# A change to a kernel

A Trainium2 kernel in Tile for eight cores. Each change is traced through the code before it is run; then its result is given, and at the end why.

## The inputs

From the reference program:

~~~python
kernel_name = 'mk_xattn_ffn_d1_seqx_r4_4e5ba6'
~~~

The reference program's inputs, by name, type and shape, before any split over the cores:

~~~text
x: bfloat16 [8, 112, 256]
ctx_768: bfloat16 [8, 375, 192]
L0_xattn_Wq: bfloat16 [256, 256]
L0_xattn_bq: bfloat16 [256]
L0_xattn_Wk: bfloat16 [192, 256]
L0_xattn_bk: bfloat16 [256]
L0_xattn_Wv: bfloat16 [192, 256]
L0_xattn_bv: bfloat16 [256]
L0_xattn_Wo: bfloat16 [256, 256]
L0_xattn_bo: bfloat16 [256]
L0_ffn_W_exp: bfloat16 [256, 1024]
L0_ffn_b_exp: bfloat16 [1024]
L0_ffn_up_weights: bfloat16 [10, 512, 2, 2]
L0_ffn_up_bias: bfloat16 [1024]
L0_ffn_down_weights: bfloat16 [10, 512, 2, 2]
L0_ffn_W_con: bfloat16 [1024, 256]
L0_ffn_b_con: bfloat16 [256]
L0_ffn_down_bias: bfloat16 [256]
~~~

## The kernel

This version passes the check below.

~~~python
import numpy as np
import ml_dtypes
import concourse.bass as bass
from concourse import mybir
BF = mybir.dt.bfloat16
F32 = mybir.dt.float32
I32 = mybir.dt.int32
ALU = mybir.AluOpType
ACTF = mybir.ActivationFunctionType
AX = mybir.AxisListType
T, D, S, CK, H, DH = 112, 256, 375, 192, 16, 16
KP, NCH = 125, 3
ALLC = ("core_a", "core_b", "hbm")
def input_shard_spec():
    return {
        "x": (ALLC, None, None),
        "ctx_768": (ALLC, None, None),
        "L0_ffn_W_exp": (None, ALLC),
        "L0_ffn_b_exp": (ALLC,),
        "L0_ffn_W_con": (None, ALLC),
    }
def _consts():
    c = np.zeros((128, 128 + 4 + 254), np.float32)
    c[:, :128] = np.eye(128)
    p = np.arange(128)
    for h in range(4):
        c[:, 128 + h] = (p % 64) // 16 == h
    off = 132
    for s in range(7):
        n = 2 ** (s + 1)
        c[:, off : off + n] = ((p >> s) & 1)[:, None]
        off += n
    return c.astype(ml_dtypes.bfloat16)
def kernel(tc, ins, outs):
    nc = tc.nc
    out = outs[0]
    V, A, G, PE, SP = nc.vector, nc.scalar, nc.gpsimd, nc.tensor, nc.sync
    ctab = nc.inline_tensor(_consts(), name="ctab")
    with (
        tc.sbuf_pool(name="sb", bufs=1) as sb,
        tc.psum_pool(name="ps", bufs=2) as psS,
        tc.psum_pool(name="po", bufs=1) as psO,
        tc.psum_pool(name="pm", bufs=2) as psM,
    ):
        def pm(shape, dt=F32):
            return psM.tile(shape, dt, name="pm")
        x_sb = sb.tile([T, D], BF, name="x_sb")
        ctx_sb = sb.tile([KP, NCH, CK], BF, name="ctx_sb")
        cst = sb.tile([128, 386], BF, name="cst")
        wq = sb.tile([128, 2, D], BF, name="wq")
        wk = sb.tile([96, 2, D], BF, name="wk")
        wv = sb.tile([96, 2, D], BF, name="wv")
        wo = sb.tile([128, 2, D], BF, name="wo")
        bqk = sb.tile([128, 3, 2], BF, name="bqk")
        rows = sb.tile([1, 3, D], BF, name="rows")
        wex = sb.tile([128, 2, 128], BF, name="wex")
        bex = sb.tile([128, 1], BF, name="bex")
        wco = sb.tile([128, 8, 32], BF, name="wco")
        upb = sb.tile([1, 1024], BF, name="upb")
        w789r = sb.tile([24, 512], BF, name="w789r")
        wt = sb.tile([128, 2, 508], BF, name="wt")
        SP.dma_start(out=x_sb[:], in_=ins["x"][0])
        A.dma_start(out=ctx_sb[:], in_=ins["ctx_768"][0].rearrange("(p c) d -> p c d", c=NCH))
        G.dma_start(out=cst[:], in_=ctab[:, :])
        SP.dma_start(out=wk[:], in_=ins["L0_xattn_Wk"].rearrange("(k p) n -> p k n", k=2))
        A.dma_start(out=wq[:], in_=ins["L0_xattn_Wq"].rearrange("(k p) n -> p k n", k=2))
        for i, n in enumerate(("bq", "bk", "bv")):
            SP.dma_start(out=bqk[:, i], in_=ins["L0_xattn_" + n].rearrange("(k p) -> p k", k=2))
        SP.dma_start(out=wv[:], in_=ins["L0_xattn_Wv"].rearrange("(k p) n -> p k n", k=2))
        pid = SP.partition_id()
        ws = (ins["L0_ffn_up_weights"], ins["L0_ffn_down_weights"])
        for m in (1, 0):
            SP.dma_start(out=w789r[12 * m : 12 * m + 12, :], in_=ws[m][7:10].rearrange("s (q p) a b -> (s q) (p a b)", q=4))
        SP.dma_start(out=wco[:], in_=ins["L0_ffn_W_con"].rearrange("(g p) c -> p g c", g=8))
        SP.dma_start(out=wex[:], in_=ins["L0_ffn_W_exp"].rearrange("(k p) n -> p k n", k=2))
        for s in range(6, -1, -1):
            for m in range(2):
                nb, rep, n = 64 >> s, 2 << s, 4 << s
                src = ws[m][s, bass.ds(pid * 64, 64)]
                src = bass.AP(src.tensor, src.offset, [[n, nb], [0, rep], [1, n]])
                d = wt[:, m, n - 4 : 2 * n - 4]
                SP.dma_start(out=d, in_=src)
        SP.dma_start(out=bex[:], in_=ins["L0_ffn_b_exp"].rearrange("(p o) -> p o", o=1))
        SP.dma_start(out=upb[:], in_=ins["L0_ffn_up_bias"].rearrange("(o n) -> o n", o=1))
        SP.dma_start(out=wo[:], in_=ins["L0_xattn_Wo"].rearrange("(k p) n -> p k n", k=2))
        for i, n in enumerate(("L0_xattn_bo", "L0_ffn_b_con", "L0_ffn_down_bias")):
            SP.dma_start(out=rows[:, i], in_=ins[n].rearrange("(o n) -> o n", o=1))
        ident = cst[:, 0:128]
        hmask = cst[:, 128:132]
        bmask = cst[:, 132:386]
        ones = sb.tile([1, 128], BF, name="ones")
        ohot = sb.tile([1, 33], BF, name="ohot")
        vaug = sb.tile([KP, NCH, H, 17], BF, name="vaug")
        G.memset(ones[:], 1.0)
        ones32 = sb.tile([33, 128], BF, name="ones32")
        G.memset(ones32[32:33, :], 1.0)
        G.memset(ohot[:], 0.0)
        G.memset(ohot[:, 32:33], 1.0)
        G.memset(vaug[:, :, :, 16:17], 1.0)
        a2a_s = sb.tile([128, 8, 65], BF, name="a2a_s")
        a2a_r = sb.tile([128, 8, 65], BF, name="a2a_r")
        u_s = sb.tile([33, 1024], BF, name="u_s")
        u_r = sb.tile([128, 2, 1024], BF, name="u_r")
        d_s = sb.tile([128, D], BF, name="d_s")
        d_r = sb.tile([128, 8, D], BF, name="d_r")
        y_s = sb.tile([T, D], BF, name="y_s")
        y_r = sb.tile([T, 8, D], BF, name="y_r")
        pt = pm([128, 4, 24], BF)
        for ab in range(4):
            PE.transpose(pt[:, ab], w789r[:].rearrange("r (p e) -> r p e", e=4)[:, :, ab], ident[:24, :24])
        w789 = sb.tile([128, 4, 24], F32, name="w789")
        V.tensor_copy(w789[:], pt[:])
        def mix(eng, m, st, X, Y, tmp, w):
            if st == 0:
                pat = "p (h l b) c -> p h l b c"
            elif st == 1:
                pat = "p (h b l) c -> p h l b c"
            else:
                pat = "p (b h l) c -> p h l b c"
            Xv = X.rearrange(pat, h=2, l=2)
            Yv = Y.rearrange(pat, h=2, l=2)
            Wq = w789[:, :, 12 * m + 4 * st : 12 * m + 4 * st + 4].rearrange("p e (h l) -> p e h l", h=2)
            for a in range(2):
                tv = tmp[:, :, 0:w].rearrange("p (h l b) c -> p h l b c", h=2, l=2)
                for b in range(2):
                    e = (2 * a + b) if m == 0 else (2 * b + a)
                    wv_ = Wq[:, e].unsqueeze(3).to_broadcast([128, 2, 2, w])
                    eng.tensor_tensor(out=tv[:, :, :, b], in0=Xv[:, :, :, b], in1=wv_, op=ALU.mult)
                eng.tensor_tensor(out=Yv[:, :, :, a], in0=tv[:, :, :, 0], in1=tv[:, :, :, 1], op=ALU.add)
        z1 = sb.tile([128, 8, 32], F32, name="z1")
        z2 = sb.tile([128, 8, 32], F32, name="z2")
        ztmp = sb.tile([128, 8, 32], F32, name="ztmp")
        mix(G, 1, 2, wco[:], z1[:], ztmp[:], 32)
        mix(G, 1, 1, z1[:], z2[:], ztmp[:], 32)
        mix(G, 1, 0, z2[:], a2a_s[:, :, 33:65], ztmp[:], 32)
        fsel = sb.tile([128, 2, 254], BF, name="fsel")
        wtv = wt[:].rearrange("p m (f b) -> p m f b", b=2)
        V.tensor_copy(fsel[:], wtv[:, :, :, 0])
        for m in range(2):
            V.copy_predicated(fsel[:, m], bmask.bitcast(mybir.dt.uint16), wtv[:, m, :, 1])
        ta = sb.tile([128, 2, 64], F32, name="ta")
        tb = sb.tile([128, 2, 64], F32, name="tb")
        mfull = sb.tile([128, 2, 128], BF, name="mfull")
        V.tensor_copy(ta[:, :, 0:2], fsel[:, :, 0:2])
        cur, nxt = ta, tb
        for s in range(1, 7):
            n = 1 << s
            f = fsel[:, :, 2 * n - 2 : 4 * n - 2].rearrange("p m (q a) -> p m a q", a=2)
            dst = mfull if s == 6 else nxt
            o = dst[:, :, 0 : 2 * n].rearrange("p m (a q) -> p m a q", a=2)
            i0 = cur[:, :, 0:n].unsqueeze(2).to_broadcast([128, 2, 2, n])
            V.tensor_tensor(out=o, in0=i0, in1=f, op=ALU.mult)
            cur, nxt = nxt, cur
        pw = pm([128, 2, 128], BF)
        for k in range(2):
            PE.transpose(pw[:, k], wex[:, k], ident)
        wexT = sb.tile([128, 257], BF, name="wexT")
        A.copy(wexT[:, 0:256].rearrange("p (k n) -> p k n", k=2), pw[:])
        G.tensor_copy(wexT[:, 256:257], bex[:])
        pg = pm([128, 257])
        PE.matmul(pg[:], mfull[:, 0], wexT[:], start=True, stop=True)
        V.tensor_copy(a2a_s[:, :, 0:32], pg[:, 0:256].rearrange("p (s n) -> p s n", s=8))
        V.tensor_copy(a2a_s[:, :, 32:33], pg[:, 256:257].unsqueeze(1).to_broadcast([128, 8, 1]))
        pmt = pm([128, 128], BF)
        PE.transpose(pmt[:], mfull[:, 1], ident)
        mdT = sb.tile([128, 128], BF, name="mdT")
        A.copy(mdT[:], pmt[:])
        cctx = tc.collective(
            replica_groups=[list(range(8))],
            shared_outs=[a2a_r[:], u_r[:], d_r[:], y_r[:]],
            sems=5,
        )
        with cctx as cc:
            n = cc.remote_dma_broadcast_einops(a2a_r[:], a2a_s[:], remote_sem=cc.sems[0], rearrange="R p S a -> S p R a")
            cc.wait_inc(cc.sems[0], n, acquire=[a2a_r[:]])
            y1 = sb.tile([128, 8, 33], F32, name="y1")
            y2 = sb.tile([128, 8, 33], F32, name="y2")
            y3 = sb.tile([128, 8, 33], BF, name="y3")
            ytmp = sb.tile([128, 8, 33], F32, name="ytmp")
            mix(V, 0, 0, a2a_r[:, :, 0:33], y1[:], ytmp[:], 33)
            mix(V, 0, 1, y1[:], y2[:], ytmp[:], 33)
            mix(V, 0, 2, y2[:], y3[:], ytmp[:], 33)
            for hh in range(2):
                pu = pm([33, 512])
                PE.matmul(pu[:], ohot[:], upb[:, 512 * hh : 512 * hh + 512], start=True, stop=False)
                for g in range(4):
                    PE.matmul(pu[:, 128 * g : 128 * g + 128], y3[:, 4 * hh + g], ident, start=False, stop=(g == 3))
                V.tensor_copy(u_s[:, 512 * hh : 512 * hh + 512], pu[:])
            pd = pm([128, 256])
            PE.matmul(pd[:], mdT[:], a2a_r[:, :, 33:65], start=True, stop=True)
            V.tensor_copy(d_s[:], pd[:])
            nu = 0
            for k in range(2):
                nu += cc.remote_dma_broadcast_einops(u_r[:, k], u_s[16 * k : 16 * k + 16, :], remote_sem=cc.sems[1 + 3 * k], repeat="R p f -> S (R p) f")
                cc.wait_inc(cc.sems[1 + 3 * k], 16, acquire=[u_r[:, k]])
            n = cc.remote_dma_broadcast_einops(d_r[:], d_s[:], remote_sem=cc.sems[2], repeat="R p f -> S p R f")
            cc.wait_inc(cc.sems[2], n, acquire=[d_r[:]])
            def rsqrt(var, y, name):
                xh = sb.tile([T, 1], F32, name=name + "xh")
                ib = sb.tile([T, 1], I32, name=name + "ib")
                tt = sb.tile([T, 1], F32, name=name + "tt")
                V.tensor_scalar(out=xh[:], in0=var, scalar1=1e-5, scalar2=0.5, op0=ALU.add, op1=ALU.mult)
                V.tensor_single_scalar(out=ib[:], in_=xh[:].bitcast(I32), scalar=1, op=ALU.logical_shift_right)
                V.tensor_scalar(out=y[:].bitcast(I32), in0=ib[:], scalar1=-1.0, scalar2=float(0x5F3759DF - 0x400000), op0=ALU.mult, op1=ALU.add)
                for _ in range(2):
                    V.scalar_tensor_tensor(out=tt[:], in0=y[:], scalar=y[:], in1=xh[:], op0=ALU.mult, op1=ALU.mult)
                    V.tensor_scalar(out=y[:], in0=tt[:], scalar1=-1.5, scalar2=y[:], op0=ALU.add, op1=ALU.mult)
            def lnorm(src, name, perm=False):
                st = sb.tile([T, 6], F32, name=name + "st")
                mv = sb.tile([T, 2], F32, name=name + "mv")
                rs = sb.tile([T, 1], F32, name=name + "rs")
                o = sb.tile([T, D], BF, name=name + "o")
                V.bn_stats(out=st[:], in_=src)
                V.bn_aggr(out=mv[:], in_=st[:])
                rsqrt(mv[:, 1:2], rs, name)
                ov, iv = o[:], src
                if perm:
                    ov = ov.rearrange("t (k r p) -> t r k p", k=2, r=8)
                    iv = iv.rearrange("t (r k p) -> t r k p", r=8, k=2)
                V.tensor_scalar(out=ov, in0=iv, scalar1=mv[:, 0:1], scalar2=rs[:], op0=ALU.subtract, op1=ALU.mult)
                return o
            pc = pm([96, 2, NCH, 128], BF)
            for c in range(NCH):
                for k in range(2):
                    PE.transpose(pc[:, k, c, 0:KP], ctx_sb[:, c, 96 * k : 96 * k + 96], ident[:KP, :KP])
            ctxT = sb.tile([96, 2, KP * NCH], BF, name="ctxT")
            A.copy(ctxT[:].rearrange("p k (c n) -> p k c n", c=NCH), pc[:, :, :, 0:KP])
            xn = lnorm(x_sb[:], "ln1")
            px = pm([128, 2, T], BF)
            for k in range(2):
                PE.transpose(px[:, k], xn[:, 128 * k : 128 * k + 128], ident[:T, :T])
            xnT = sb.tile([128, 2, T], BF, name="xnT")
            V.tensor_copy(xnT[:], px[:])
            kT = sb.tile([128, 2, KP * NCH], BF, name="kT")
            qb = sb.tile([128, 2, 4, T], BF, name="qb")
            bq32 = sb.tile([128, 3, 2], F32, name="bq32")
            G.tensor_copy(bq32[:], bqk[:])
            for g in range(2):
                pk = pm([128, KP * NCH])
                for k in range(2):
                    PE.matmul(pk[:], wk[:, k, 128 * g : 128 * g + 128], ctxT[:, k], start=(k == 0), stop=(k == 1))
                A.activation(kT[:, g], pk[:], ACTF.Identity, bias=bq32[:, 1, g : g + 1])
                pq = pm([128, T])
                for k in range(2):
                    PE.matmul(pq[:], wq[:, k, 128 * g : 128 * g + 128], xnT[:, k], start=(k == 0), stop=(k == 1))
                V.scalar_tensor_tensor(
                    out=qb[:, g],
                    in0=pq[:].unsqueeze(1).to_broadcast([128, 4, T]),
                    scalar=bq32[:, 0, g : g + 1],
                    in1=hmask.unsqueeze(2).to_broadcast([128, 4, T]),
                    op0=ALU.add,
                    op1=ALU.mult,
                )
            for c in range(NCH):
                pv = pm([KP, D])
                for k in range(2):
                    PE.matmul(pv[:], ctxT[:, k, KP * c : KP * c + KP], wv[:, k], start=(k == 0), stop=(k == 1))
                V.tensor_copy(vaug[:, c, :, 0:16], pv[:].rearrange("p (h d) -> p h d", h=H))
            attn = sb.tile([T, H, DH], BF, name="attn")
            rden = sb.tile([T, H], F32, name="rden")
            attnT = sb.tile([128, 2, T], BF, name="attnT")
            for g in range(2):
                po = psO.tile([T, 8, 17], F32, name="po")
                for c in range(NCH):
                    psc = psS.tile([KP, 2, 512], F32, name="psc")
                    for q in range(2):
                        PE.matmul(
                            psc[:, q, 0:448],
                            kT[64 * q : 64 * q + 64, g, KP * c : KP * c + KP],
                            qb[64 * q : 64 * q + 64, g],
                            start=True,
                            stop=True,
                        )
                    pexp = sb.tile([KP, 8, T], BF, name=f"pexp{g}{c}")
                    A.activation(pexp[:].rearrange("p (q h) t -> p q (h t)", q=2), psc[:, :, 0:448], ACTF.Exp, scale=0.25)
                    for h in range(8):
                        PE.matmul(po[:, h], pexp[:, h], vaug[:, c, 8 * g + h], start=(c == 0 and h == 0), stop=(c == 2 and h == 7))
                V.reciprocal(rden[:, 8 * g : 8 * g + 8], po[:, :, 16])
                V.tensor_tensor(
                    out=attn[:, 8 * g : 8 * g + 8],
                    in0=po[:, :, 0:16],
                    in1=rden[:, 8 * g : 8 * g + 8].unsqueeze(2).to_broadcast([T, 8, 16]),
                    op=ALU.mult,
                )
                pa = pm([128, T], BF)
                PE.transpose(pa[:], attn[:, 8 * g : 8 * g + 8].rearrange("p h d -> p (h d)"), ident[:T, :T])
                V.tensor_scalar(out=attnT[:, g], in0=pa[:], scalar1=bq32[:, 2, g : g + 1], scalar2=None, op0=ALU.add)
            px1 = pm([T, D])
            PE.matmul(px1[:], ones[:, 0:T], rows[:, 0], start=True, stop=False)
            for g in range(2):
                PE.matmul(px1[:], attnT[:, g], wo[:, g], start=False, stop=(g == 1))
            x1 = sb.tile([T, D], F32, name="x1")
            V.tensor_tensor(out=x1[:], in0=px1[:], in1=x_sb[:], op=ALU.add)
            xn2 = lnorm(x1[:], "ln2", perm=True)
            px2 = pm([128, 2, T], BF)
            for k in range(2):
                PE.transpose(px2[:, k], xn2[:, 128 * k : 128 * k + 128], ident[:T, :T])
            xn2T = sb.tile([128, 2, T], BF, name="xn2T")
            V.tensor_copy(xn2T[:], px2[:])
            gT = sb.tile([128, 8, T], BF, name="gT")
            for hh in range(2):
                ph = pm([128, 4, T])
                for g in range(4):
                    gg = 4 * hh + g
                    PE.matmul(ph[:, g], u_s[32:33, 128 * gg : 128 * gg + 128], ones32[32:33, 0:T], start=(g == 0), stop=False)
                    for k in range(2):
                        PE.matmul(ph[:, g], u_r[:, k, 128 * gg : 128 * gg + 128], xn2T[:, k], start=False, stop=(g == 3 and k == 1))
                A.activation(gT[:, 4 * hh : 4 * hh + 4], ph[:], ACTF.Gelu)
            py = pm([T, D])
            for i in (1, 2):
                PE.matmul(py[:], ones[:, 0:T], rows[:, i], start=(i == 1), stop=False)
            for g in range(8):
                PE.matmul(py[:], gT[:, g], d_r[:, g], start=False, stop=(g == 7))
            V.tensor_tensor(out=y_s[:], in0=py[:], in1=x1[:], op=ALU.add)
            n = cc.remote_dma_broadcast_einops(y_r[:], y_s[:], remote_sem=cc.sems[3], repeat="R p f -> S p R f")
            cc.wait_inc(cc.sems[3], n, acquire=[y_r[:]])
        SP.dma_start(out=out.rearrange("r p f -> p r f"), in_=y_r[:])
~~~

## The check

Each version is built for the chip and then run in the instruction-level simulator with its race detector on. The run must end, and the outputs must be finite and agree with the reference within bounds. A version can fail by a data race, a semaphore race, a deadlock, NaN or inf, wrong values, a read of memory that it has not written, or a refusal by the build. The simulator fills memory that was never written with NaN and refuses most reads of bytes that still belong to an earlier tile. Tile gives a tile its slot at its first write; tiles of one tag take their slots in the order in which the code first writes them, while other ready work may be reordered; a deadlock over slots is found when the kernel is built.

## Change 1, to the kernel above

~~~diff
--- before.py
+++ after.py
@@ -1,13 +1,11 @@
 import numpy as np
 import ml_dtypes
 import concourse.bass as bass
-from concourse import mybir
+from concourse import masks, mybir
 BF = mybir.dt.bfloat16
 F32 = mybir.dt.float32
-I32 = mybir.dt.int32
 ALU = mybir.AluOpType
 ACTF = mybir.ActivationFunctionType
-AX = mybir.AxisListType
 T, D, S, CK, H, DH = 112, 256, 375, 192, 16, 16
 KP, NCH = 125, 3
 ALLC = ("core_a", "core_b", "hbm")
@@ -17,301 +15,359 @@
         "ctx_768": (ALLC, None, None),
         "L0_ffn_W_exp": (None, ALLC),
         "L0_ffn_b_exp": (ALLC,),
-        "L0_ffn_W_con": (None, ALLC),
     }
-def _consts():
-    c = np.zeros((128, 128 + 4 + 254), np.float32)
-    c[:, :128] = np.eye(128)
-    p = np.arange(128)
-    for h in range(4):
-        c[:, 128 + h] = (p % 64) // 16 == h
-    off = 132
+def _block_consts():
+    c = np.zeros((128, 7 * 128 + 127), np.float32)
+    b, r = np.arange(128)[:, None] // 64, np.arange(128)[:, None] % 64
+    i = np.arange(128)[None, :]
     for s in range(7):
-        n = 2 ** (s + 1)
-        c[:, off : off + n] = ((p >> s) & 1)[:, None]
-        off += n
+        c[:, 128 * s : 128 * s + 128] = ((i >> (s + 1)) == (r >> s)) & (((i >> s) & 1) == b)
+        n = 1 << s
+        c[:, 896 + n - 1 : 896 + 2 * n - 1] = (r % n) == np.arange(n)[None, :]
     return c.astype(ml_dtypes.bfloat16)
+def _sel_consts():
+    c = np.zeros((8, 24, 4, 28), np.float32)
+    for core in range(8):
+        b0, b1, b2 = core & 1, (core >> 1) & 1, core >> 2
+        for m in range(2):
+            for g0 in range(2):
+                c[core, 12 * m + 2 * b2 + b1, 2 * g0 + b0, 14 * m + g0] = 1
+                for g1 in range(2):
+                    c[core, 12 * m + 4 + 2 * b2 + g0, 2 * g1 + b1, 14 * m + 2 + 2 * g1 + g0] = 1
+                    for g2 in range(2):
+                        c[core, 12 * m + 8 + 2 * g1 + g0, 2 * g2 + b2, 14 * m + 6 + 4 * g2 + 2 * g1 + g0] = 1
+    return c.reshape(8 * 24, 112).astype(ml_dtypes.bfloat16)
 def kernel(tc, ins, outs):
     nc = tc.nc
     out = outs[0]
     V, A, G, PE, SP = nc.vector, nc.scalar, nc.gpsimd, nc.tensor, nc.sync
-    ctab = nc.inline_tensor(_consts(), name="ctab")
+    ctab = nc.inline_tensor(_block_consts(), name="ctab")
+    stab = nc.inline_tensor(_sel_consts(), name="stab")
     with (
         tc.sbuf_pool(name="sb", bufs=1) as sb,
         tc.psum_pool(name="ps", bufs=2) as psS,
         tc.psum_pool(name="po", bufs=1) as psO,
         tc.psum_pool(name="pm", bufs=2) as psM,
+        tc.psum_pool(name="pf", bufs=1) as psF,
     ):
         def pm(shape, dt=F32):
             return psM.tile(shape, dt, name="pm")
-        x_sb = sb.tile([T, D], BF, name="x_sb")
-        ctx_sb = sb.tile([KP, NCH, CK], BF, name="ctx_sb")
-        cst = sb.tile([128, 386], BF, name="cst")
-        wq = sb.tile([128, 2, D], BF, name="wq")
-        wk = sb.tile([96, 2, D], BF, name="wk")
-        wv = sb.tile([96, 2, D], BF, name="wv")
-        wo = sb.tile([128, 2, D], BF, name="wo")
-        bqk = sb.tile([128, 3, 2], BF, name="bqk")
-        rows = sb.tile([1, 3, D], BF, name="rows")
-        wex = sb.tile([128, 2, 128], BF, name="wex")
-        bex = sb.tile([128, 1], BF, name="bex")
-        wco = sb.tile([128, 8, 32], BF, name="wco")
-        upb = sb.tile([1, 1024], BF, name="upb")
-        w789r = sb.tile([24, 512], BF, name="w789r")
-        wt = sb.tile([128, 2, 508], BF, name="wt")
-        SP.dma_start(out=x_sb[:], in_=ins["x"][0])
-        A.dma_start(out=ctx_sb[:], in_=ins["ctx_768"][0].rearrange("(p c) d -> p c d", c=NCH))
-        G.dma_start(out=cst[:], in_=ctab[:, :])
+        def pf(shape, dt=F32):
+            return psF.tile(shape, dt, name="pf")
+        def st(shape, dt, name):
+            return sb.tile(shape, dt, name=name)
+        x_sb = st([T, D], BF, "x_sb")
+        ctx_sb = st([KP, NCH, CK], BF, "ctx_sb")
+        cst = st([128, 1023], BF, "cst")
+        sel = st([24, 112], BF, "sel")
+        wq = st([128, 2, D], BF, "wq")
+        wk = st([96, 2, D], BF, "wk")
+        wv = st([96, 2, D], BF, "wv")
+        wo = st([128, 2, D], BF, "wo")
+        bqk = st([128, 3, 2], BF, "bqk")
+        rows = st([1, 3, D], BF, "rows")
+        wex = st([128, 2, 128], BF, "wex")
+        wexT = st([128, 257], BF, "wexT")
+        wco = st([128, 8, D], BF, "wco")
+        upb = st([1, 1024], BF, "upb")
+        w789r = st([24, 512], BF, "w789r")
+        wt = st([128, 2, 7, 4], BF, "wt")
+        ws = (ins["L0_ffn_up_weights"], ins["L0_ffn_down_weights"])
+        def col(i):
+            return ins[i].rearrange("(k p) -> p k", k=2)
+        SP.dma_start(out=ctx_sb[:], in_=ins["ctx_768"][0].rearrange("(p c) d -> p c d", c=NCH))
+        A.dma_start(out=x_sb[:], in_=ins["x"][0])
         SP.dma_start(out=wk[:], in_=ins["L0_xattn_Wk"].rearrange("(k p) n -> p k n", k=2))
         A.dma_start(out=wq[:], in_=ins["L0_xattn_Wq"].rearrange("(k p) n -> p k n", k=2))
-        for i, n in enumerate(("bq", "bk", "bv")):
-            SP.dma_start(out=bqk[:, i], in_=ins["L0_xattn_" + n].rearrange("(k p) -> p k", k=2))
+        SP.dma_start(out=bqk[:, 1], in_=col("L0_xattn_bk"))
+        SP.dma_start(out=bqk[:, 0], in_=col("L0_xattn_bq"))
         SP.dma_start(out=wv[:], in_=ins["L0_xattn_Wv"].rearrange("(k p) n -> p k n", k=2))
+        SP.dma_start(out=cst[:], in_=ctab[:, :])
         pid = SP.partition_id()
-        ws = (ins["L0_ffn_up_weights"], ins["L0_ffn_down_weights"])
-        for m in (1, 0):
+        for m in range(2):
+            src = ws[m][0:7, bass.ds(pid * 64, 64)]
+            for b in range(2):
+                SP.dma_start(out=wt[64 * b : 64 * b + 64, m], in_=src.rearrange("s r a b -> r s (a b)"))
+        SP.dma_start(out=sel[:], in_=stab[bass.ds(pid * 24, 24), :])
+        for m in range(2):
             SP.dma_start(out=w789r[12 * m : 12 * m + 12, :], in_=ws[m][7:10].rearrange("s (q p) a b -> (s q) (p a b)", q=4))
+        SP.dma_start(out=wex[:], in_=ins["L0_ffn_W_exp"].rearrange("(k p) n -> p k n", k=2))
+        SP.dma_start(out=wexT[:, 256:257], in_=ins["L0_ffn_b_exp"].rearrange("(p o) -> p o", o=1))
+        SP.dma_start(out=bqk[:, 2], in_=col("L0_xattn_bv"))
         SP.dma_start(out=wco[:], in_=ins["L0_ffn_W_con"].rearrange("(g p) c -> p g c", g=8))
-        SP.dma_start(out=wex[:], in_=ins["L0_ffn_W_exp"].rearrange("(k p) n -> p k n", k=2))
-        for s in range(6, -1, -1):
-            for m in range(2):
-                nb, rep, n = 64 >> s, 2 << s, 4 << s
-                src = ws[m][s, bass.ds(pid * 64, 64)]
-                src = bass.AP(src.tensor, src.offset, [[n, nb], [0, rep], [1, n]])
-                d = wt[:, m, n - 4 : 2 * n - 4]
-                SP.dma_start(out=d, in_=src)
-        SP.dma_start(out=bex[:], in_=ins["L0_ffn_b_exp"].rearrange("(p o) -> p o", o=1))
+        SP.dma_start(out=wo[:], in_=ins["L0_xattn_Wo"].rearrange("(k p) n -> p k n", k=2))
         SP.dma_start(out=upb[:], in_=ins["L0_ffn_up_bias"].rearrange("(o n) -> o n", o=1))
-        SP.dma_start(out=wo[:], in_=ins["L0_xattn_Wo"].rearrange("(k p) n -> p k n", k=2))
         for i, n in enumerate(("L0_xattn_bo", "L0_ffn_b_con", "L0_ffn_down_bias")):
             SP.dma_start(out=rows[:, i], in_=ins[n].rearrange("(o n) -> o n", o=1))
-        ident = cst[:, 0:128]
-        hmask = cst[:, 128:132]
-        bmask = cst[:, 132:386]
-        ones = sb.tile([1, 128], BF, name="ones")
-        ohot = sb.tile([1, 33], BF, name="ohot")
-        vaug = sb.tile([KP, NCH, H, 17], BF, name="vaug")
+        idt = st([128, 128], BF, "idt")
+        hmask = st([128, 4], BF, "hmask")
+        ones = st([8, 128], BF, "ones")
+        vaug = st([KP, NCH, H, 17], BF, "vaug")
+        epst = st([T, 1], F32, "epst")
+        warm = st([128, 512], BF, "warm")
+        V.memset(warm[:], 0.0)
+        V.memset(epst[:], 1e-5)
+        masks.make_identity(nc, idt[:])
+        ident = idt[:]
+        hm = hmask[:].rearrange("p (u h) -> p u h", u=1)
+        V.tensor_reduce(out=hmask[:], in_=idt[:].rearrange("p (s h e) -> p h s e", s=2, h=4), axis=mybir.AxisListType.XY, op=ALU.max)
         G.memset(ones[:], 1.0)
-        ones32 = sb.tile([33, 128], BF, name="ones32")
-        G.memset(ones32[32:33, :], 1.0)
-        G.memset(ohot[:], 0.0)
-        G.memset(ohot[:, 32:33], 1.0)
         G.memset(vaug[:, :, :, 16:17], 1.0)
-        a2a_s = sb.tile([128, 8, 65], BF, name="a2a_s")
-        a2a_r = sb.tile([128, 8, 65], BF, name="a2a_r")
-        u_s = sb.tile([33, 1024], BF, name="u_s")
-        u_r = sb.tile([128, 2, 1024], BF, name="u_r")
-        d_s = sb.tile([128, D], BF, name="d_s")
-        d_r = sb.tile([128, 8, D], BF, name="d_r")
-        y_s = sb.tile([T, D], BF, name="y_s")
-        y_r = sb.tile([T, 8, D], BF, name="y_r")
-        pt = pm([128, 4, 24], BF)
-        for ab in range(4):
-            PE.transpose(pt[:, ab], w789r[:].rearrange("r (p e) -> r p e", e=4)[:, :, ab], ident[:24, :24])
-        w789 = sb.tile([128, 4, 24], F32, name="w789")
-        V.tensor_copy(w789[:], pt[:])
-        def mix(eng, m, st, X, Y, tmp, w):
-            if st == 0:
-                pat = "p (h l b) c -> p h l b c"
-            elif st == 1:
-                pat = "p (h b l) c -> p h l b c"
-            else:
-                pat = "p (b h l) c -> p h l b c"
-            Xv = X.rearrange(pat, h=2, l=2)
-            Yv = Y.rearrange(pat, h=2, l=2)
-            Wq = w789[:, :, 12 * m + 4 * st : 12 * m + 4 * st + 4].rearrange("p e (h l) -> p e h l", h=2)
-            for a in range(2):
-                tv = tmp[:, :, 0:w].rearrange("p (h l b) c -> p h l b c", h=2, l=2)
-                for b in range(2):
-                    e = (2 * a + b) if m == 0 else (2 * b + a)
-                    wv_ = Wq[:, e].unsqueeze(3).to_broadcast([128, 2, 2, w])
-                    eng.tensor_tensor(out=tv[:, :, :, b], in0=Xv[:, :, :, b], in1=wv_, op=ALU.mult)
-                eng.tensor_tensor(out=Yv[:, :, :, a], in0=tv[:, :, :, 0], in1=tv[:, :, :, 1], op=ALU.add)
-        z1 = sb.tile([128, 8, 32], F32, name="z1")
-        z2 = sb.tile([128, 8, 32], F32, name="z2")
-        ztmp = sb.tile([128, 8, 32], F32, name="ztmp")
-        mix(G, 1, 2, wco[:], z1[:], ztmp[:], 32)
-        mix(G, 1, 1, z1[:], z2[:], ztmp[:], 32)
-        mix(G, 1, 0, z2[:], a2a_s[:, :, 33:65], ztmp[:], 32)
-        fsel = sb.tile([128, 2, 254], BF, name="fsel")
-        wtv = wt[:].rearrange("p m (f b) -> p m f b", b=2)
-        V.tensor_copy(fsel[:], wtv[:, :, :, 0])
-        for m in range(2):
-            V.copy_predicated(fsel[:, m], bmask.bitcast(mybir.dt.uint16), wtv[:, m, :, 1])
-        ta = sb.tile([128, 2, 64], F32, name="ta")
-        tb = sb.tile([128, 2, 64], F32, name="tb")
-        mfull = sb.tile([128, 2, 128], BF, name="mfull")
-        V.tensor_copy(ta[:, :, 0:2], fsel[:, :, 0:2])
-        cur, nxt = ta, tb
-        for s in range(1, 7):
-            n = 1 << s
-            f = fsel[:, :, 2 * n - 2 : 4 * n - 2].rearrange("p m (q a) -> p m a q", a=2)
-            dst = mfull if s == 6 else nxt
-            o = dst[:, :, 0 : 2 * n].rearrange("p m (a q) -> p m a q", a=2)
-            i0 = cur[:, :, 0:n].unsqueeze(2).to_broadcast([128, 2, 2, n])
-            V.tensor_tensor(out=o, in0=i0, in1=f, op=ALU.mult)
-            cur, nxt = nxt, cur
-        pw = pm([128, 2, 128], BF)
+        for _ in range(5):
+            pw0 = psS.tile([128, 2, 512], F32, name="psc")
+            PE.matmul(pw0[:, 0], warm[:, 0:128], warm[:], start=True, stop=True)
+        u_p = st([128, 2, 1024], BF, "u_p")
+        u_s = st([16, 2, 1024], BF, "u_s")
+        u_r = st([128, 2, 1024], BF, "u_r")
+        b_s = st([1, 1024], BF, "b_s")
+        b_r = st([8, 1024], BF, "b_r")
+        d_s = st([128, D], BF, "d_s")
+        d_r = st([128, 8, D], BF, "d_r")
+        y_s = st([T, D], BF, "y_s")
+        y_r = st([T, 8, D], BF, "y_r")
+        def lnorm(src, name, perm=False):
+            sta = st([T, 6], F32, name + "st")
+            mv = st([T, 2], F32, name + "mv")
+            ln = st([T, 1], F32, name + "ln")
+            rs = st([T, 1], F32, name + "rs")
+            o = st([T, D], BF, name + "o")
+            V.bn_stats(out=sta[:], in_=src)
+            V.bn_aggr(out=mv[:], in_=sta[:])
+            A.activation(ln[:], mv[:, 1:2], ACTF.Ln, bias=epst[:])
+            A.activation(rs[:], ln[:], ACTF.Exp, scale=-0.5)
+            ov, iv = o[:], src
+            if perm:
+                ov = ov.rearrange("t (k r p) -> t r k p", k=2, r=8)
+                iv = iv.rearrange("t (r k p) -> t r k p", r=8, k=2)
+            V.tensor_scalar(out=ov, in0=iv, scalar1=mv[:, 0:1], scalar2=rs[:], op0=ALU.subtract, op1=ALU.mult)
+            return o
+        pc = pm([96, 2, NCH, 128], BF)
+        for c in range(NCH):
+            for k in range(2):
+                PE.transpose(pc[:, k, c, 0:KP], ctx_sb[:, c, 96 * k : 96 * k + 96], ident[:KP, :KP])
+        ctxT = st([96, 2, KP * NCH], BF, "ctxT")
+        ctv = ctxT[:].rearrange("p k (c n) -> p k c n", c=NCH)
+        A.copy(ctv[:, 0], pc[:, 0, :, 0:KP])
+        V.tensor_copy(ctv[:, 1], pc[:, 1, :, 0:KP])
+        xn = lnorm(x_sb[:], "ln1")
+        px = pm([128, 2, T], BF)
         for k in range(2):
-            PE.transpose(pw[:, k], wex[:, k], ident)
-        wexT = sb.tile([128, 257], BF, name="wexT")
-        A.copy(wexT[:, 0:256].rearrange("p (k n) -> p k n", k=2), pw[:])
-        G.tensor_copy(wexT[:, 256:257], bex[:])
-        pg = pm([128, 257])
-        PE.matmul(pg[:], mfull[:, 0], wexT[:], start=True, stop=True)
-        V.tensor_copy(a2a_s[:, :, 0:32], pg[:, 0:256].rearrange("p (s n) -> p s n", s=8))
-        V.tensor_copy(a2a_s[:, :, 32:33], pg[:, 256:257].unsqueeze(1).to_broadcast([128, 8, 1]))
-        pmt = pm([128, 128], BF)
-        PE.transpose(pmt[:], mfull[:, 1], ident)
-        mdT = sb.tile([128, 128], BF, name="mdT")
-        A.copy(mdT[:], pmt[:])
+            PE.transpose(px[:, k], xn[:, 128 * k : 128 * k + 128], ident[:T, :T])
+        xnT = st([128, 2, T], BF, "xnT")
+        V.tensor_copy(xnT[:], px[:])
+        kT = st([128, 2, KP * NCH], BF, "kT")
+        qb = st([128, 2, 4, T], BF, "qb")
+        bq32 = st([128, 3, 2], F32, "bq32")
+        G.tensor_copy(bq32[:, 0:2], bqk[:, 0:2])
+        G.tensor_copy(bq32[:, 2], bqk[:, 2])
+        def proj(g):
+            pk = pm([128, KP * NCH])
+            for k in range(2):
+                PE.matmul(pk[:], wk[:, k, 128 * g : 128 * g + 128], ctxT[:, k], start=(k == 0), stop=(k == 1))
+            A.activation(kT[:, g], pk[:], ACTF.Identity, bias=bq32[:, 1, g : g + 1])
+            pq = pm([128, T])
+            for k in range(2):
+                PE.matmul(pq[:], wq[:, k, 128 * g : 128 * g + 128], xnT[:, k], start=(k == 0), stop=(k == 1))
+            V.scalar_tensor_tensor(
+                out=qb[:, g],
+                in0=pq[:].unsqueeze(1).to_broadcast([128, 4, T]),
+                scalar=bq32[:, 0, g : g + 1],
+                in1=hmask[:].unsqueeze(2).to_broadcast([128, 4, T]),
+                op0=ALU.add,
+                op1=ALU.mult,
+            )
+        def vproj(c):
+            pv = pm([KP, D])
+            for k in range(2):
+                PE.matmul(pv[:], ctxT[:, k, KP * c : KP * c + KP], wv[:, k], start=(k == 0), stop=(k == 1))
+            V.tensor_copy(vaug[:, c, :, 0:16], pv[:].rearrange("p (h d) -> p h d", h=H))
+        attn = st([T, H, DH], BF, "attn")
+        rden = st([T, H], F32, "rden")
+        attnT = st([128, 2, T], BF, "attnT")
+        def scores(g, c):
+            psc = psS.tile([KP, 2, 512], F32, name="psc")
+            for q in range(2):
+                PE.matmul(
+                    psc[:, q, 0:448],
+                    kT[64 * q : 64 * q + 64, g, KP * c : KP * c + KP],
+                    qb[64 * q : 64 * q + 64, g],
+                    start=True,
+                    stop=True,
+                )
+            pexp = st([KP, 8, T], BF, f"pexp{g}{c}")
+            A.activation(pexp[:].rearrange("p (q h) t -> p q (h t)", q=2), psc[:, :, 0:448], ACTF.Exp, scale=0.25)
+            return pexp
+        def pvmm(g, c, po, pexp):
+            for h in range(8):
+                PE.matmul(po[:, h], pexp[:, h], vaug[:, c, 8 * g + h], start=(c == 0 and h == 0), stop=(c == 2 and h == 7))
+        def norm(g, po):
+            V.reciprocal(rden[:, 8 * g : 8 * g + 8], po[:, :, 16])
+            V.tensor_tensor(
+                out=attn[:, 8 * g : 8 * g + 8],
+                in0=po[:, :, 0:16],
+                in1=rden[:, 8 * g : 8 * g + 8].unsqueeze(2).to_broadcast([T, 8, 16]),
+                op=ALU.mult,
+            )
+            pa = pm([128, T], BF)
+            PE.transpose(pa[:], attn[:, 8 * g : 8 * g + 8].rearrange("p h d -> p (h d)"), ident[:T, :T])
+            V.tensor_scalar(out=attnT[:, g], in0=pa[:], scalar1=bq32[:, 2, g : g + 1], scalar2=None, op0=ALU.add)
+        proj(0)
+        pe = {}
+        pe[0, 0] = scores(0, 0)
+        pe[0, 1] = scores(0, 1)
+        proj(1)
+        for c in range(NCH):
+            vproj(c)
+        pe[0, 2] = scores(0, 2)
+        po = psO.tile([T, 8, 17], F32, name="po")
+        pvmm(0, 0, po, pe[0, 0])
+        pe[1, 0] = scores(1, 0)
+        pvmm(0, 1, po, pe[0, 1])
+        pe[1, 1] = scores(1, 1)
+        pvmm(0, 2, po, pe[0, 2])
+        pe[1, 2] = scores(1, 2)
+        norm(0, po)
+        po = psO.tile([T, 8, 17], F32, name="po")
+        for c in range(NCH):
+            pvmm(1, c, po, pe[1, c])
+        norm(1, po)
         cctx = tc.collective(
             replica_groups=[list(range(8))],
-            shared_outs=[a2a_r[:], u_r[:], d_r[:], y_r[:]],
-            sems=5,
+            shared_outs=[u_s[:], u_r[:], b_r[:], d_r[:], y_r[:]],
+            shared_ins=[u_p[:]],
+            sems=6,
         )
         with cctx as cc:
-            n = cc.remote_dma_broadcast_einops(a2a_r[:], a2a_s[:], remote_sem=cc.sems[0], rearrange="R p S a -> S p R a")
-            cc.wait_inc(cc.sems[0], n, acquire=[a2a_r[:]])
-            y1 = sb.tile([128, 8, 33], F32, name="y1")
-            y2 = sb.tile([128, 8, 33], F32, name="y2")
-            y3 = sb.tile([128, 8, 33], BF, name="y3")
-            ytmp = sb.tile([128, 8, 33], F32, name="ytmp")
-            mix(V, 0, 0, a2a_r[:, :, 0:33], y1[:], ytmp[:], 33)
-            mix(V, 0, 1, y1[:], y2[:], ytmp[:], 33)
-            mix(V, 0, 2, y2[:], y3[:], ytmp[:], 33)
-            for hh in range(2):
-                pu = pm([33, 512])
-                PE.matmul(pu[:], ohot[:], upb[:, 512 * hh : 512 * hh + 512], start=True, stop=False)
-                for g in range(4):
-                    PE.matmul(pu[:, 128 * g : 128 * g + 128], y3[:, 4 * hh + g], ident, start=False, stop=(g == 3))
-                V.tensor_copy(u_s[:, 512 * hh : 512 * hh + 512], pu[:])
-            pd = pm([128, 256])
-            PE.matmul(pd[:], mdT[:], a2a_r[:, :, 33:65], start=True, stop=True)
-            V.tensor_copy(d_s[:], pd[:])
-            nu = 0
-            for k in range(2):
-                nu += cc.remote_dma_broadcast_einops(u_r[:, k], u_s[16 * k : 16 * k + 16, :], remote_sem=cc.sems[1 + 3 * k], repeat="R p f -> S (R p) f")
-                cc.wait_inc(cc.sems[1 + 3 * k], 16, acquire=[u_r[:, k]])
-            n = cc.remote_dma_broadcast_einops(d_r[:], d_s[:], remote_sem=cc.sems[2], repeat="R p f -> S p R f")
-            cc.wait_inc(cc.sems[2], n, acquire=[d_r[:]])
-            def rsqrt(var, y, name):
-                xh = sb.tile([T, 1], F32, name=name + "xh")
-                ib = sb.tile([T, 1], I32, name=name + "ib")
-                tt = sb.tile([T, 1], F32, name=name + "tt")
-                V.tensor_scalar(out=xh[:], in0=var, scalar1=1e-5, scalar2=0.5, op0=ALU.add, op1=ALU.mult)
-                V.tensor_single_scalar(out=ib[:], in_=xh[:].bitcast(I32), scalar=1, op=ALU.logical_shift_right)
-                V.tensor_scalar(out=y[:].bitcast(I32), in0=ib[:], scalar1=-1.0, scalar2=float(0x5F3759DF - 0x400000), op0=ALU.mult, op1=ALU.add)
-                for _ in range(2):
-                    V.scalar_tensor_tensor(out=tt[:], in0=y[:], scalar=y[:], in1=xh[:], op0=ALU.mult, op1=ALU.mult)
-                    V.tensor_scalar(out=y[:], in0=tt[:], scalar1=-1.5, scalar2=y[:], op0=ALU.add, op1=ALU.mult)
-            def lnorm(src, name, perm=False):
-                st = sb.tile([T, 6], F32, name=name + "st")
-                mv = sb.tile([T, 2], F32, name=name + "mv")
-                rs = sb.tile([T, 1], F32, name=name + "rs")
-                o = sb.tile([T, D], BF, name=name + "o")
-                V.bn_stats(out=st[:], in_=src)
-                V.bn_aggr(out=mv[:], in_=st[:])
-                rsqrt(mv[:, 1:2], rs, name)
-                ov, iv = o[:], src
-                if perm:
-                    ov = ov.rearrange("t (k r p) -> t r k p", k=2, r=8)
-                    iv = iv.rearrange("t (r k p) -> t r k p", r=8, k=2)
-                V.tensor_scalar(out=ov, in0=iv, scalar1=mv[:, 0:1], scalar2=rs[:], op0=ALU.subtract, op1=ALU.mult)
-                return o
-            pc = pm([96, 2, NCH, 128], BF)
-            for c in range(NCH):
-                for k in range(2):
-                    PE.transpose(pc[:, k, c, 0:KP], ctx_sb[:, c, 96 * k : 96 * k + 96], ident[:KP, :KP])
-            ctxT = sb.tile([96, 2, KP * NCH], BF, name="ctxT")
-            A.copy(ctxT[:].rearrange("p k (c n) -> p k c n", c=NCH), pc[:, :, :, 0:KP])
-            xn = lnorm(x_sb[:], "ln1")
-            px = pm([128, 2, T], BF)
-            for k in range(2):
-                PE.transpose(px[:, k], xn[:, 128 * k : 128 * k + 128], ident[:T, :T])
-            xnT = sb.tile([128, 2, T], BF, name="xnT")
-            V.tensor_copy(xnT[:], px[:])
-            kT = sb.tile([128, 2, KP * NCH], BF, name="kT")
-            qb = sb.tile([128, 2, 4, T], BF, name="qb")
-            bq32 = sb.tile([128, 3, 2], F32, name="bq32")
-            G.tensor_copy(bq32[:], bqk[:])
-            for g in range(2):
-                pk = pm([128, KP * NCH])
-                for k in range(2):
-                    PE.matmul(pk[:], wk[:, k, 128 * g : 128 * g + 128], ctxT[:, k], start=(k == 0), stop=(k == 1))
-                A.activation(kT[:, g], pk[:], ACTF.Identity, bias=bq32[:, 1, g : g + 1])
-                pq = pm([128, T])
-                for k in range(2):
-                    PE.matmul(pq[:], wq[:, k, 128 * g : 128 * g + 128], xnT[:, k], start=(k == 0), stop=(k == 1))
-                V.scalar_tensor_tensor(
-                    out=qb[:, g],
-                    in0=pq[:].unsqueeze(1).to_broadcast([128, 4, T]),
-                    scalar=bq32[:, 0, g : g + 1],
-                    in1=hmask.unsqueeze(2).to_broadcast([128, 4, T]),
-                    op0=ALU.add,
-                    op1=ALU.mult,
-                )
-            for c in range(NCH):
-                pv = pm([KP, D])
-                for k in range(2):
-                    PE.matmul(pv[:], ctxT[:, k, KP * c : KP * c + KP], wv[:, k], start=(k == 0), stop=(k == 1))
-                V.tensor_copy(vaug[:, c, :, 0:16], pv[:].rearrange("p (h d) -> p h d", h=H))
-            attn = sb.tile([T, H, DH], BF, name="attn")
-            rden = sb.tile([T, H], F32, name="rden")
-            attnT = sb.tile([128, 2, T], BF, name="attnT")
-            for g in range(2):
-                po = psO.tile([T, 8, 17], F32, name="po")
-                for c in range(NCH):
-                    psc = psS.tile([KP, 2, 512], F32, name="psc")
-                    for q in range(2):
-                        PE.matmul(
-                            psc[:, q, 0:448],
-                            kT[64 * q : 64 * q + 64, g, KP * c : KP * c + KP],
-                            qb[64 * q : 64 * q + 64, g],
-                            start=True,
-                            stop=True,
-                        )
-                    pexp = sb.tile([KP, 8, T], BF, name=f"pexp{g}{c}")
-                    A.activation(pexp[:].rearrange("p (q h) t -> p q (h t)", q=2), psc[:, :, 0:448], ACTF.Exp, scale=0.25)
-                    for h in range(8):
-                        PE.matmul(po[:, h], pexp[:, h], vaug[:, c, 8 * g + h], start=(c == 0 and h == 0), stop=(c == 2 and h == 7))
-                V.reciprocal(rden[:, 8 * g : 8 * g + 8], po[:, :, 16])
-                V.tensor_tensor(
-                    out=attn[:, 8 * g : 8 * g + 8],
-                    in0=po[:, :, 0:16],
-                    in1=rden[:, 8 * g : 8 * g + 8].unsqueeze(2).to_broadcast([T, 8, 16]),
+            pcs = pf([128, 28])
+            for e in range(4):
+                PE.matmul(pcs[:], w789r[:].rearrange("r (p e) -> r p e", e=4)[:, :, e], sel[:, 28 * e : 28 * e + 28], start=(e == 0), stop=(e == 3))
+            pcv = pcs[:].rearrange("p (m v) -> p m v", m=2)
+            c78 = st([128, 2, 2, 2], F32, "c78")
+            call = st([128, 2, 2, 4], F32, "call")
+            c7s = st([128, 2, 14], F32, "c7s")
+            V.tensor_copy(c7s[:], pcv)
+            G.tensor_tensor(
+                out=c78[:],
+                in0=c7s[:, :, 2:6].rearrange("p m (a g) -> p m a g", a=2),
+                in1=c7s[:, :, 0:2].unsqueeze(2).to_broadcast([128, 2, 2, 2]),
+                op=ALU.mult,
+            )
+            G.tensor_tensor(
+                out=call[:],
+                in0=c7s[:, :, 6:14].rearrange("p m (a g) -> p m a g", a=2),
+                in1=c78[:].rearrange("p m a g -> p m (a g)").unsqueeze(2).to_broadcast([128, 2, 2, 4]),
+                op=ALU.mult,
+            )
+            cv = call[:].rearrange("p m a g -> p m (a g)")
+            dc = st([128, 8, 128], BF, "dc")
+            G.tensor_tensor(
+                out=dc[:],
+                in0=ident.unsqueeze(1).to_broadcast([128, 8, 128]),
+                in1=cv[:, 0].unsqueeze(2).to_broadcast([128, 8, 128]),
+                op=ALU.mult,
+            )
+            wsel = st([128, 2, 7, 2], BF, "wsel")
+            wtv = wt[:].rearrange("p m s (a b) -> p m s a b", b=2)
+            for b in range(2):
+                G.tensor_copy(wsel[64 * b : 64 * b + 64], wtv[64 * b : 64 * b + 64, :, :, :, b])
+            wexp = st([128, 508], BF, "wexp")
+            pfs = pf([128, 508])
+            for s in range(7):
+                n = 1 << s
+                seg = slice(4 * n - 4, 8 * n - 4)
+                G.tensor_tensor(
+                    out=wexp[:, seg].rearrange("p (m a q) -> p m a q", m=2, a=2),
+                    in0=wsel[:, :, s].unsqueeze(3).to_broadcast([128, 2, 2, n]),
+                    in1=cst[:, 896 + n - 1 : 896 + 2 * n - 1].unsqueeze(1).unsqueeze(1).to_broadcast([128, 2, 2, n]),
                     op=ALU.mult,
                 )
-                pa = pm([128, T], BF)
-                PE.transpose(pa[:], attn[:, 8 * g : 8 * g + 8].rearrange("p h d -> p (h d)"), ident[:T, :T])
-                V.tensor_scalar(out=attnT[:, g], in0=pa[:], scalar1=bq32[:, 2, g : g + 1], scalar2=None, op0=ALU.add)
+                PE.matmul(pfs[:, seg], cst[:, 128 * s : 128 * s + 128], wexp[:, seg], start=(s == 0), stop=(s == 6))
+            ta = st([128, 2, 64], F32, "ta")
+            tb = st([128, 2, 64], F32, "tb")
+            mfull = st([128, 2, 128], BF, "mfull")
+            V.tensor_copy(ta[:, :, 0:2], pfs[:, 0:4].rearrange("p (m a) -> p m a", m=2))
+            cur, nxt = ta, tb
+            for s in range(1, 7):
+                n = 1 << s
+                dst = mfull if s == 6 else nxt
+                V.tensor_tensor(
+                    out=dst[:, :, 0 : 2 * n].rearrange("p m (a q) -> p m a q", a=2),
+                    in0=cur[:, :, 0:n].unsqueeze(2).to_broadcast([128, 2, 2, n]),
+                    in1=pfs[:, 4 * n - 4 : 8 * n - 4].rearrange("p (m a q) -> p m a q", m=2, a=2),
+                    op=ALU.mult,
+                )
+                cur, nxt = nxt, cur
+            pw = pf([128, 2, 128], BF)
+            for k in range(2):
+                PE.transpose(pw[:, k], wex[:, k], ident)
+            V.tensor_copy(wexT[:, 0:256].rearrange("p (k n) -> p k n", k=2), pw[:])
+            pg = pf([128, 257])
+            PE.matmul(pg[:], mfull[:, 0], wexT[:], start=True, stop=True)
+            gTx = st([128, 257], BF, "gTx")
+            V.tensor_copy(gTx[:, 0:256].rearrange("q (k r p) -> q r k p", k=2, r=8), pg[:, 0:256].rearrange("q (r k p) -> q r k p", r=8, k=2))
+            V.tensor_copy(gTx[:, 256:257], pg[:, 256:257])
+            for hh in range(2):
+                dch = dc[:, 4 * hh : 4 * hh + 4].rearrange("p g j -> p (g j)")
+                for k in range(2):
+                    pu = pf([128, 512])
+                    PE.matmul(pu[:], gTx[:, 128 * k : 128 * k + 128], dch, start=True, stop=True)
+                    V.tensor_copy(u_p[:, k, 512 * hh : 512 * hh + 512], pu[:])
+                pb = pf([1, 512])
+                PE.matmul(pb[:], gTx[:, 256:257], dch, start=True, stop=True)
+                V.tensor_copy(b_s[:, 512 * hh : 512 * hh + 512], pb[:])
+            n = cc.remote_dma_broadcast_einops(u_s[:], u_p[:], remote_sem=cc.sems[0], reduce="R (S p) k f -> S p k f", op=ALU.add, local_sem=cc.sems[5])
+            cc.wait_inc(cc.sems[0], n, acquire_for_writing=[u_p[:]])
+            cc.wait_inc(cc.sems[5], nc.gpsimd.remote_dma_broadcast_local_sem_inc, acquire=[u_s[:]], acquire_for_writing=[u_p[:]])
+            n = cc.remote_dma_broadcast_einops(u_r[:], u_s[:], remote_sem=cc.sems[1], repeat="R p k f -> S (R p) k f")
+            cc.wait_inc(cc.sems[1], n, acquire=[u_r[:]])
+            n = cc.remote_dma_broadcast_einops(b_r[:], b_s[:], remote_sem=cc.sems[2], repeat="R p f -> S (R p) f")
+            cc.wait_inc(cc.sems[2], n, acquire=[b_r[:]])
+            pmt = pf([128, 128], BF)
+            PE.transpose(pmt[:], mfull[:, 1], ident)
+            mdT = st([128, 8, 128], BF, "mdT")
+            V.tensor_tensor(
+                out=mdT[:],
+                in0=pmt[:].unsqueeze(1).to_broadcast([128, 8, 128]),
+                in1=cv[:, 1].unsqueeze(2).to_broadcast([128, 8, 128]),
+                op=ALU.mult,
+            )
+            pd = pf([128, 256])
+            for g in range(8):
+                PE.matmul(pd[:], mdT[:, g], wco[:, g], start=(g == 0), stop=(g == 7))
+            V.tensor_copy(d_s[:], pd[:])
+            n = cc.remote_dma_broadcast_einops(d_r[:], d_s[:], remote_sem=cc.sems[3], repeat="R p f -> S p R f")
+            cc.wait_inc(cc.sems[3], n, acquire=[d_r[:]])
             px1 = pm([T, D])
-            PE.matmul(px1[:], ones[:, 0:T], rows[:, 0], start=True, stop=False)
+            PE.matmul(px1[:], ones[0:1, 0:T], rows[:, 0], start=True, stop=False)
             for g in range(2):
                 PE.matmul(px1[:], attnT[:, g], wo[:, g], start=False, stop=(g == 1))
-            x1 = sb.tile([T, D], F32, name="x1")
+            x1 = st([T, D], F32, "x1")
             V.tensor_tensor(out=x1[:], in0=px1[:], in1=x_sb[:], op=ALU.add)
+            ph = psS.tile([128, 2, 512], F32, name="psc")
+            for hh in range(2):
+                for g in range(4):
+                    gs = 512 * hh + 128 * g
+                    PE.matmul(ph[:, hh, T * g : T * g + T], upb[:, gs : gs + 128], ones[0:1, 0:T], start=(g == 0), stop=False)
+                    PE.matmul(ph[:, hh, T * g : T * g + T], b_r[:, gs : gs + 128], ones[:, 0:T], start=False, stop=False)
+            py = psO.tile([T, D], F32, name="po")
+            for i in (1, 2):
+                PE.matmul(py[:], ones[0:1, 0:T], rows[:, i], start=(i == 1), stop=False)
             xn2 = lnorm(x1[:], "ln2", perm=True)
             px2 = pm([128, 2, T], BF)
             for k in range(2):
                 PE.transpose(px2[:, k], xn2[:, 128 * k : 128 * k + 128], ident[:T, :T])
-            xn2T = sb.tile([128, 2, T], BF, name="xn2T")
+            xn2T = st([128, 2, T], BF, "xn2T")
             V.tensor_copy(xn2T[:], px2[:])
-            gT = sb.tile([128, 8, T], BF, name="gT")
+            gT = st([128, 8, T], BF, "gT")
             for hh in range(2):
-                ph = pm([128, 4, T])
                 for g in range(4):
-                    gg = 4 * hh + g
-                    PE.matmul(ph[:, g], u_s[32:33, 128 * gg : 128 * gg + 128], ones32[32:33, 0:T], start=(g == 0), stop=False)
                     for k in range(2):
-                        PE.matmul(ph[:, g], u_r[:, k, 128 * gg : 128 * gg + 128], xn2T[:, k], start=False, stop=(g == 3 and k == 1))
-                A.activation(gT[:, 4 * hh : 4 * hh + 4], ph[:], ACTF.Gelu)
-            py = pm([T, D])
-            for i in (1, 2):
-                PE.matmul(py[:], ones[:, 0:T], rows[:, i], start=(i == 1), stop=False)
+                        gs = 512 * hh + 128 * g
+                        PE.matmul(ph[:, hh, T * g : T * g + T], u_r[:, k, gs : gs + 128], xn2T[:, k], start=False, stop=(g == 3 and k == 1))
+                A.activation(gT[:, 4 * hh : 4 * hh + 4].rearrange("p g t -> p (g t)"), ph[:, hh, 0:448], ACTF.Gelu)
             for g in range(8):
                 PE.matmul(py[:], gT[:, g], d_r[:, g], start=False, stop=(g == 7))
             V.tensor_tensor(out=y_s[:], in0=py[:], in1=x1[:], op=ALU.add)
-            n = cc.remote_dma_broadcast_einops(y_r[:], y_s[:], remote_sem=cc.sems[3], repeat="R p f -> S p R f")
-            cc.wait_inc(cc.sems[3], n, acquire=[y_r[:]])
+            n = cc.remote_dma_broadcast_einops(y_r[:], y_s[:], remote_sem=cc.sems[4], repeat="R p f -> S p R f")
+            cc.wait_inc(cc.sems[4], n, acquire=[y_r[:]])
         SP.dma_start(out=out.rearrange("r p f -> p r f"), in_=y_r[:])
~~~

### Trace

1. The diff in order.
 - Constants: `_block_consts` gives `cst` [128,1023]; `_sel_consts` gives `sel` [24,112] through `stab`.
 - Sharding: `L0_ffn_W_con` loses its entry, and `wco` becomes [128,8,256].
 - PSUM: a new pool `pf`, bufs=1.
 - Loads: `wt` becomes [128,2,7,4], `wexT[:, 256:257]` is loaded directly, and `idt` and `hmask` are built on chip.
 - Warm-up: five matmuls into tag `psc`.
 - `lnorm` uses Ln and Exp in place of the bit trick.
 - Attention moves ahead of the collective and is interleaved.
 - The all-to-all and `mix` go; their place is taken by `pcs`, `dc`, `wexp`, `pfs`, `gTx`, `u_p`, a reduce into `u_s`, and broadcasts into `u_r`, `b_r`, `d_r`, `y_r`, on six semaphores.
 - `ph` moves to `psc` and `py` to `po`.

2. PSUM space. `psc` is 2×512×4 = 4096 bytes, two banks, times two slots: 4. `po` takes 1, `pm` 2, `pf` 1. The total is 8, and the Trainium skill's PSUM page gives 8 banks per partition. The widest `pf` tile, `pu`, is 512×4 = 2048 bytes; `pc` is 2×3×128×2 = 1536. All fit.

3. Do the slots cycle? The `pf` order is `pcs, pfs, pw, pg, pu, pu, pb, pu, pu, pb, pmt, pd`. `pcs` is drained by `V.tensor_copy(c7s[:], pcv)`; `pfs` by the six products; `pg` by the two `gTx` copies before the first `pu`; `dc` needs only `c7s`; `pmt` is drained by `mdT` before `pd`. No later `pf` tile is needed to release an earlier one. For `psc`, the five warm tiles are never read, then come six scores, each released by its Exp, then `ph`. For `po`, group 0 ends in `norm(0, po)`, group 1 in `norm(1, po)`, then `py`. In `pm`, each of `pk, pq, pv, pa` has a reader needing no later `pm` tile. No cycle appears.

4. Are the selection matrices right? `pfs[i,m,a,q]` sums over p=(b,r) of `cst[p,128s+i]`·`wexp`. The mask keeps b = bit s of i and r>>s = i>>(s+1); the second constant keeps r mod n = q. One term remains: w[(i>>(s+1))·n+q, a, bit s]. The old source stepped n/4 rows per block with repeat 2<<s and selected b by the same bit, so they agree. Trip s=0: n=1, seg 0:4, constant column 896. Trip s=3: n=8, seg 28:60, columns 903:911. Trip s=6: n=64, seg 252:508, columns 959:1023. All are inside 508 and 1023.

5. Does `start=(s == 0)` lose segments? The first matmul clears the bank's bits in all four quadrants; each later segment has its own columns with clear bits, so it overwrites. This is the first idiom on the PSUM page of the Trainium skill. `ph` does it per bank: `start=(g == 0)` per `hh`, bias and `b_r` added, and later `u_r` accumulates on the same columns. `pcs` accumulates four e on one region from `start=(e == 0)`.

6. Product chain: s=1 reads `ta[0:2]` and writes `tb[0:4]`; s=5 writes `tb[0:64]`; s=6 reads 64 and writes `mfull[0:128]`. Each `tensor_tensor` takes one PSUM input, as allowed.

7. Coefficients. The old stage 0 used row 2h+l with e=2a+b; for a core with bits b2,b1,b0 that is row 2·b2+b1, e=2·g0+b0, as in `_sel_consts`. Stage 1 has (h,l)=(b2,g0), b=b1, e=2·g1+b1; stage 2 has (g1,g0), e=2·g2+b2. Both match. For m=1 the old e=2b+a with input g and output core bit gives the same numbers in reverse order. `c78` and `call` multiply along (g1,g0), then (g2,g1,g0): 8 values. Columns per m are 2+4+8=14, twice 28, times four 112.

8. Up path. `dc[q,g,j]` = ident·coef, so `pu[c,(g j)]` = gTx[j,c]·coef[j,g], this core's term. `gTx` is reordered to (k r p), so partition 16S+p of `u_p[:, k]` is input row 32S+16k+p, the order used by `lnorm(..., perm=True)`. Each `u_s` is [16,2,1024] and `u_r` collects (R p)=128 partitions. The bias partials go to eight rows of `b_r`, summed by `ones[:, 0:T]` with K=8, and `upb` is added once. Down: `mdT[k,g,m]` = mfull1[m,k]·coef, summed over g with the full `wco`; it equals the old z followed by `pd`. Rounding of partials and of eight terms to BF is of bf16 size; the bounds are not printed.

9. Engine legality. Every `G.` compute reads SBUF, such as `c7s`, `ident`, `wtv`, `wsel` or `cst`. `pcs` is evacuated by V first. `wexp`'s [128,2,2,n] operands have three free dimensions. The `wsel` copies start at partitions 0 and 64 on both sides. `A.copy(ctv[:, 0], ...)` beside `V.tensor_copy(ctv[:, 1], ...)` reads one bank from two engines; Tile orders same-bank pairs within a tensor. Scores with different row tiles go to `psc[:, q]`, separate banks.

10. First writers. `idt` comes from `make_identity`; `hmask` is the max over (s,e) of the identity, 1 where h=(p%64)//16, the old mask. `epst` is memset before Ln. `vaug` column 16 is memset, 0:16 written by `vproj`. `bq32[:, 2]` is copied on its own after its load. `wexT` column 256 comes from DMA and the rest from V before `pg`. The function `st` is not shadowed, since the statistics tile is now `sta`.

11. Is the reduce ordered? `u_p` is in `shared_ins`, `u_s` in `shared_outs`. The wait on `cc.sems[5]` has `acquire=[u_s[:]]`, that on `cc.sems[0]` has `acquire_for_writing=[u_p[:]]`. A push with remote completion would want `u_s` acquired on `sems[0]`. The listing of `u_p` as shared input instead fits a receiver that reads peers' `u_p`: the local count ends its own sum, the remote count says peers have finished reading. Under that reading the next broadcast of `u_s` follows `sems[5]`. Whether the builder's reduce first writes or adds onto an empty `u_s` is not printed, so no fault rests on it. The remaining waits use sems 1, 2, 3 and 4 once each with their returned n, and 0 to 5 fit `sems=6`.

12. Removed waits: those on `a2a_r` and the two `16` waits for `u_r` leave with their transfers; the single `u_r` transfer covers both k.

13. Weighing: shapes, banks and arithmetic close. The riskiest new access is the broadcast's read of `u_s` after the reduce, closed by the `cc.sems[5]` wait with `acquire=[u_s[:]]`. A race or a refusal in that reduce is the main remaining possibility; bf16 summation is a lesser one. The forecast is a pass.

Verdict before the run: it passes the check (chance of passing: 77 in 100).

### Result

The version failed with a data race.

~~~text
concourse.bass_interp.WorkerRaceCondition: Worker process crashed during simulation: 1 (exit code 1), 2 (exit code 1), 3 (exit code 1), 4 (exit code 1), 5 (exit code 1), 6 (exit code 1), 7 (exit code 1), 8 (exit code 1)
Worker 1 raised bass_rust.RaceCondition: Multi-core race on u_p_176: prior op issued by core 0, current op issued by core 7 (detected on core 0)
READ(u_p_176) without proper synchronization with prior op WRITE(u_p_176) which is core 0 DVE instruction #31, but this READ is only synchronized with core 0 DVE instructions through #0.
Prior Instruction I-392 : DVE TensorCopy wait:S[PE_88]>=106 out=[dt.bfloat16@u_p_176_set:[[2048, 128], [1, 512]]] in=[dt.float32@pf_390_set:[[512, 128], [1, 512]]]  update:S[DVE_88]++1 layer=timed_kernel
Current Instruction I-408 :  PL RemoteDMABroadcastHostgenTriggerAnt wait:S[monotonic_255]>=R[Pool_monotonic_255_cnt] out=[dt.bfloat16@u_s_177_set:[[2048, 16], [1, 2048]]] in=[dt.bfloat16@u_p_176_set:[[2048, 128], [1, 2048]]] contiguous_bytes=4096 remote_sem=101 remote_sem_name=collective_0_88 local_sem_update=SyncUpdate(sync_type='semaphore', id=106, ant_name='collective_5_88', update_mode='sem-add-imm', update_value=16, update_reg=None) src_stride_d=4194304 src_stride_i=262144 src_stride_j=0 dst_stride_s=0 dst_stride_i=262144 dst_stride_j=0 dim_i=16 dim_j=1 dst_shared=False cce=1 cce_dtype=6  [cut]
Prior Instruction Traceback:
File "kernel.py", line 314, in kernel
V.tensor_copy(u_p[:, k, 512 * hh : 512 * hh + 512], pu[:])
Current Instruction Traceback:
File "kernel.py", line 318, in kernel
n = cc.remote_dma_broadcast_einops(u_s[:], u_p[:], remote_sem=cc.sems[0], reduce="R (S p) k f -> S p k f", op=ALU.add, local_sem=cc.sems[5])
~~~

## Trying a fix

Step 11 found that receivers read peers' `u_p`, but did not ask what tells a peer that it is written. The message has core 7's Pool I-408, a `reduce=` pull, reading core 0's `u_p_176` written by DVE I-392, instruction #31, while core 7 knows core 0's DVE only through #0. The copy `V.tensor_copy(u_p[:, k, ...], pu[:])` stands inside `with cctx as cc:`. Likely each core's ready signal for `shared_ins=[u_p[:]]` is made at entry and covers only earlier writes, so these copies come too late. Both waits follow the pull and guard `u_s` and rewriting. One repair is to finish `u_p` before entry. None of the code up to `b_s` uses `cc`, so it can move ahead whole. The other sends are pushes from this core's own sources, so they lack this slip.

~~~diff
--- before.py
+++ after.py
@@ -232,11 +232,5 @@
             pvmm(1, c, po, pe[1, c])
         norm(1, po)
-        cctx = tc.collective(
-            replica_groups=[list(range(8))],
-            shared_outs=[u_s[:], u_r[:], b_r[:], d_r[:], y_r[:]],
-            shared_ins=[u_p[:]],
-            sems=6,
-        )
-        with cctx as cc:
+        def partials():
             pcs = pf([128, 28])
             for e in range(4):
@@ -316,4 +310,13 @@
                 PE.matmul(pb[:], gTx[:, 256:257], dch, start=True, stop=True)
                 V.tensor_copy(b_s[:, 512 * hh : 512 * hh + 512], pb[:])
+            return mfull, cv
+        mfull, cv = partials()
+        cctx = tc.collective(
+            replica_groups=[list(range(8))],
+            shared_outs=[u_s[:], u_r[:], b_r[:], d_r[:], y_r[:]],
+            shared_ins=[u_p[:]],
+            sems=6,
+        )
+        with cctx as cc:
             n = cc.remote_dma_broadcast_einops(u_s[:], u_p[:], remote_sem=cc.sems[0], reduce="R (S p) k f -> S p k f", op=ALU.add, local_sem=cc.sems[5])
             cc.wait_inc(cc.sems[0], n, acquire_for_writing=[u_p[:]])
~~~

All four `u_p` copies now precede the collective, so its ready signal can follow them and each peer's pull is ordered after the writes. Only `mfull` and `cv` are used later, and both are returned. Tile order, PSUM slots and semaphore counts stay as they were. The remaining risks are that entry does not cover `shared_ins` as supposed, and a hidden fault in the local count or the sum's bf16 rounding. A pass is likelier. Chance of passing: 84 in 100.

The patched version passed the check.

The run confirms that placing the collective after the four `u_p` copies satisfies the check; the patched version was not run on a chip. It supplies the order that the race detector found missing and keeps the `reduce=` pull. That entry sends a readiness signal for `shared_ins` remains a guess at left-out lines, though the run agrees with it. The move gives up having the collective open while the partials are computed. Moving only the lines that `u_p` needs was not tried.

## Why change 1 failed

The deciding rule is the tools' own: a broadcast with `reduce=` is a read, in which each receiver pulls its slice from all 8 cores' sources. A core's own dependencies cover only its own copies into `u_p`, so the peers' copies need an order from core to core. Before the change the transfer was a `rearrange=` push from the sender's own `a2a_s`, which local order protected.

No printed run shows harm on a chip.

The trace in hindsight. Step 11 went wrong. It read the transfer correctly as "a receiver that reads peers' `u_p`" and saw that the remote count says peers have finished reading. It then asked only about what follows the pull: when `u_s` is ready and when `u_p` may be rewritten. It also noted `u_p` in `shared_ins`, but did not compare the place where the collective is entered with the place where `u_p` is written. Between the last `V.tensor_copy(u_p[...], pu[:])` and the reduce stand only the `pb` matmul and the copy into `b_s`; the entry stands before all of them. The patched version, which differs only in that order, passes.

Step 13 repeated the omission by naming the read of `u_s` as the riskiest access, although its third sentence kept a race or a refusal in the reduce as the main remaining possibility. Step 12 listed the wait on `a2a_r` that left, without noting that the removed transfer was a push, so the replacement needed an order the old one did not.

To carry over. For every `reduce=` pull, and above all where it replaces a push (`rearrange=` or `repeat=`), look for what orders every peer's write of its source before the pull, and check whether the source is written before or after the collective is entered; the waits on the pull's own semaphores come too late to give that order.
